# Pool row gathers: a filler memset after each indirect DMA, with its own SBUF buffer

A Trainium2 kernel in raw Bass, reviewed for correctness before it was run.

## The reference

~~~python
import numpy as np
import jax
import jax.numpy as jnp
def _softmax(x, axis=-1):
    return jax.nn.softmax(x, axis=axis)
def _gelu(x):
    return jax.nn.gelu(x, approximate=True)
def _silu(x):
    return jax.nn.silu(x)
def _sigmoid(x):
    return jax.nn.sigmoid(x)
def _layernorm(x, axis=-1, eps=1e-05):
    m = jnp.mean(x, axis=axis, keepdims=True)
    v = jnp.var(x, axis=axis, keepdims=True)
    return (x - m) / jnp.sqrt(v + eps)
def _scatter_add(tgt, idx, src, axis=0):
    return tgt.at[idx].add(src)
def _segment_sum(src, seg, n):
    return jax.ops.segment_sum(src, seg, n)
kernel_name = 'mk_gnn_resnorm_d2_gnn_r8_9bbbae'
def setup_inputs(seed: int=0):
    np.random.seed(seed)
    _w = jnp.asarray
    def _rec_inputs():
        import jax
        import jax.numpy as jnp
        _gk = jax.random.key(seed)
        x = -0.0003713 + 1 * jax.random.normal(jax.random.fold_in(_gk, 1), (12500, 128), jnp.float32)
        _s = jax.random.randint(jax.random.fold_in(_gk, 2), (100000,), 0, 12500, jnp.int32)
        _d = jax.random.randint(jax.random.fold_in(_gk, 3), (100000,), 0, 12500, jnp.int32)
        _loop = jnp.arange(12500, dtype=jnp.int32)
        src = jnp.concatenate([_s, _d, _loop])
        dst = jnp.concatenate([_d, _s, _loop])
        _o = jnp.argsort(dst, stable=True)
        src = src[_o]
        dst = dst[_o]
        edge_type_8 = jax.random.randint(jax.random.fold_in(_gk, 13), (212500,), 0, 8, jnp.int32)
        return (x, src, dst, edge_type_8)
    x, src, dst, edge_type_8 = _rec_inputs()
    def _L0_gnn_setup():
        import jax, jax.numpy as jnp
        import numpy as np
        N_ENT = 12500
        def _rgcn_layer(x, W, SW, b, src, dst, rel):
            xt = jnp.einsum('nd,rde->rne', x, W)
            msg = xt[rel, src]
            agg = jax.ops.segment_sum(msg, dst, num_segments=x.shape[0])
            return jax.nn.relu(agg + x @ SW + b)
        key = jax.random.key(seed)
        ks = jax.random.split(key, 8)
        d, R, E = (128, 8, 75000)
        scale = 1.0 / np.sqrt(d)
        return {'entity_emb': jax.random.normal(ks[0], (N_ENT, d), dtype=jnp.float32), 'w1': jax.random.normal(ks[1], (R, d, d), dtype=jnp.float32) * scale, 'sl1': jax.random.normal(ks[2], (d, d), dtype=jnp.float32) * scale, 'b1': jnp.zeros((d,), dtype=jnp.float32), 'w2': jax.random.normal(ks[3], (R, d, d), dtype=jnp.float32) * scale, 'sl2': jax.random.normal(ks[4], (d, d), dtype=jnp.float32) * scale, 'b2': jnp.zeros((d,), dtype=jnp.float32), 'edge_index': jax.random.randint(ks[5], (2, E), 0, N_ENT, dtype=jnp.int64), 'edge_type': jax.random.randint(ks[6], (E,), 0, R, dtype=jnp.int64)}
    _L0_gnn_all = _L0_gnn_setup()
    _L0_gnn_in = {k: v for k, v in _L0_gnn_all.items() if k in ('w1', 'sl1', 'b1', 'w2', 'sl2', 'b2')}
    del _L0_gnn_all
    def _L1_gnn_setup():
        import jax, jax.numpy as jnp
        import numpy as np
        N_NODES = 12500
        N_EDGES = 400000
        D_IN = 128
        D_HID = 128
        D_OUT = 128
        key = jax.random.key(seed)
        ks = jax.random.split(key, 7)
        x = jax.random.normal(ks[0], (N_NODES, D_IN), dtype=jnp.float32)
        src = jax.random.randint(ks[1], (N_EDGES,), 0, N_NODES, dtype=jnp.int32)
        dst = jax.random.randint(ks[2], (N_EDGES,), 0, N_NODES, dtype=jnp.int32)
        W1 = jax.random.normal(ks[3], (D_IN, D_HID), dtype=jnp.float32) * D_IN ** (-0.5)
        b1 = jax.random.normal(ks[4], (D_HID,), dtype=jnp.float32) * 0.01
        W2 = jax.random.normal(ks[5], (D_HID, D_OUT), dtype=jnp.float32) * D_HID ** (-0.5)
        b2 = jax.random.normal(ks[6], (D_OUT,), dtype=jnp.float32) * 0.01
        return {'x': x, 'src': src, 'dst': dst, 'W1': W1, 'b1': b1, 'W2': W2, 'b2': b2}
    _L1_gnn_all = _L1_gnn_setup()
    _L1_gnn_in = {k: v for k, v in _L1_gnn_all.items() if k in ('W1', 'b1', 'W2', 'b2')}
    del _L1_gnn_all
    return {'x': x, 'src': src, 'dst': dst, 'edge_type_8': edge_type_8, 'L0_gnn_w1': _L0_gnn_in['w1'], 'L0_gnn_sl1': _L0_gnn_in['sl1'], 'L0_gnn_b1': _L0_gnn_in['b1'], 'L0_gnn_w2': _L0_gnn_in['w2'], 'L0_gnn_sl2': _L0_gnn_in['sl2'], 'L0_gnn_b2': _L0_gnn_in['b2'], 'L1_gnn_W1': _L1_gnn_in['W1'], 'L1_gnn_b1': _L1_gnn_in['b1'], 'L1_gnn_W2': _L1_gnn_in['W2'], 'L1_gnn_b2': _L1_gnn_in['b2']}
def reference(x, src, dst, edge_type_8, L0_gnn_w1, L0_gnn_sl1, L0_gnn_b1, L0_gnn_w2, L0_gnn_sl2, L0_gnn_b2, L1_gnn_W1, L1_gnn_b1, L1_gnn_W2, L1_gnn_b2):
    import jax
    import jax.numpy as jnp
    def _L0_gnn_ref(entity_emb, w1, sl1, b1, w2, sl2, b2, edge_index, edge_type):
        import jax, jax.numpy as jnp
        import numpy as np
        N_ENT = 12500
        def _rgcn_layer(x, W, SW, b, src, dst, rel):
            xt = jnp.einsum('nd,rde->rne', x, W)
            msg = xt[rel, src]
            agg = jax.ops.segment_sum(msg, dst, num_segments=x.shape[0])
            return jax.nn.relu(agg + x @ SW + b)
        src, dst = (edge_index[0], edge_index[1])
        x = _rgcn_layer(entity_emb, w1, sl1, b1, src, dst, edge_type)
        x = _rgcn_layer(x, w2, sl2, b2, src, dst, edge_type)
        return x
    def _L1_gnn_ref(x, src, dst, W1, b1, W2, b2):
        import jax, jax.numpy as jnp
        import numpy as np
        N_NODES = 12500
        N_EDGES = 400000
        D_IN = 128
        D_HID = 128
        D_OUT = 128
        N = x.shape[0]
        deg = jax.ops.segment_sum(jnp.ones_like(dst, dtype=jnp.float32), dst, num_segments=N)
        d_invsqrt = jnp.maximum(deg, 1.0) ** (-0.5)
        d_invsqrt = d_invsqrt[:, None]
        feat = jax.nn.relu(x @ W1 + b1)
        h = feat * d_invsqrt
        agg = jax.ops.segment_sum(h[src], dst, num_segments=N)
        feat = feat - agg * d_invsqrt
        return feat @ W2 + b2
    edge_index = jnp.stack([src, dst])
    x = _layernorm(x + _L0_gnn_ref(x, L0_gnn_w1, L0_gnn_sl1, L0_gnn_b1, L0_gnn_w2, L0_gnn_sl2, L0_gnn_b2, edge_index, edge_type_8), axis=-1)
    x = _layernorm(x + _L1_gnn_ref(x, src, dst, L1_gnn_W1, L1_gnn_b1, L1_gnn_W2, L1_gnn_b2), axis=-1)
    return x
_drawn_inputs = setup_inputs
def setup_inputs(seed=0):
    import zlib
    import numpy as np
    out = dict(_drawn_inputs(seed))
    spreads = {'L0_gnn_b1': (0.0, 0.1), 'L0_gnn_b2': (0.0, 0.8)}
    factors = {'L1_gnn_b1': 8.0, 'L1_gnn_b2': 5.92}
    for name, (base, spread) in spreads.items():
        noise = np.random.default_rng([zlib.crc32(name.encode()), seed]).standard_normal(out[name].shape)
        drawn = base * np.exp(spread * noise) if base else spread * noise
        out[name] = jnp.asarray(drawn.astype(out[name].dtype))
    for name, factor in factors.items():
        out[name] = (out[name] * factor).astype(out[name].dtype)
    return out
~~~

## The kernel before

This version passed the check below.

Parts that the change does not touch are left out, as marked.

~~~python
import concourse.bass as bass
from concourse import mybir
from contextlib import ExitStack
F32 = mybir.dt.float32
I32 = mybir.dt.int32
BF16 = mybir.dt.bfloat16
U8 = mybir.dt.uint8
ALU = mybir.AluOpType
ACT = mybir.ActivationFunctionType
AX = mybir.AxisListType
P = 128
D = 128
N = 12500
E = 212500
NREL = 8
EPS = 1e-5
KG = 7
GN = 64
TN = 16
TK = TN * NREL
RING = 8
PAIR = 2
PR = RING // PAIR
PT = PAIR * KG
BUFS = 2
UN = RING * KG
TB = 119
NTB = 14
NT = TB * NTB
NG = NT // KG
IT = NG // RING
TILES = -(-E // P)
class Part:
    def __init__(self, at, tiles):
        self.at, self.tiles, self.groups = at, tiles, len(tiles)
        self.pairs = range(at, at + len(tiles) // PAIR)
    def of(self, h):
        return self.tiles[h - self.at * PAIR]
FULL = Part(0, [KG] * RING)
LEFT = Part(0, [min(KG, TILES - g * KG) for g in range(IT * RING, NG)])
LEFT_PARTS = [Part(0, LEFT.tiles[:PAIR]), Part(1, LEFT.tiles[PAIR:])]
ENDS = len(LEFT.pairs)
NGP = NG // PAIR
OFFS = 16
assert NT % KG == 0 and min(LEFT.tiles) > 0 and NG % PAIR == 0 and RING % PAIR == 0 and PR % BUFS == 0
assert LEFT.groups % PAIR == 0 and BUFS < ENDS < PR and PAIR == BUFS and PT <= OFFS
CH = 436
CB = 4
CP = CH // CB
LASTN = 256
LASTB = LASTN // P
HEAD = N - LASTN
LAG = 2
NCH = IT - LAG + 2
WIDE = HEAD - (NCH - 2) * CH
WIDEP = WIDE // CB
BANK = 512
NB = (NCH - 1) * CB + LASTB
NPAD = -(-N // P) * P
ACC = NPAD + GN
assert CH == CP * CB and CP <= WIDEP <= P and WIDE == WIDEP * CB and LASTN == LASTB * P
NODE_BITS = 5
NODES = 1 << NODE_BITS
COLS = GN // NODES + 1
SPOTS = COLS * NODES
DEG_COLS = NPAD // NODES
assert NPAD % NODES == 0
DEG_PARTS = 4
DEG_ROWS = DEG_COLS // DEG_PARTS
assert DEG_COLS % DEG_PARTS == 0 and DEG_ROWS <= P
SETS = 2
IOTA_BANK = 3
EARLY = [0, PT, PT + KG]
TURN = PR - 1
assert IT % SETS == 1 and PR == 4
assert LEFT_PARTS[1].at + len(LEFT_PARTS[1].pairs) == TURN and max(EARLY) <= PT + KG
class Chain:
    def __init__(self, eng, sem, base):
        self.eng, self.sem, self.base, self.n = eng, sem, base, 0
    def then(self, ins):
        ins.then_inc(self.sem, 1)
        self.n += 1
        self.eng.wait_ge(self.sem, self.base + self.n)
def gate(eng, passed):
    eng.sem_inc(passed, 1)
def bc_last(ap, n):
    return ap.unsqueeze(len(ap.shape)).broadcast_to([*ap.shape, n])
def build(nc, x, src, dst, rel, w1, sl1, b1, w2, sl2, b2, gw1, gb1, gw2, gb2, out):
    with ExitStack() as top:
        def sb(name, shape, dt=F32):
            return top.enter_context(nc.sbuf_tensor(name, shape, dt))
        def scratch(name, *shape):
            return nc.dram_tensor(name, shape, F32, kind="Internal").ap()
        x1_d, part_d, h_d = (scratch(n, N, D) for n in ("x1_d", "part_d", "h_d"))
        dinv_d = scratch("dinv_d", NPAD)
        c = Shared()
        c.W = [sb("w1s", [P, NREL, D]), sb("w2s", [P, NREL, D])]
        c.SL = [sb("sl1s", [P, D]), sb("sl2s", [P, D])]
        c.B = [sb("b1s", [P, 1]), sb("b2s", [P, 1])]
        c.GW = [sb("gw1s", [P, D]), sb("gw2s", [P, D])]
        c.GB = [sb("gb1s", [P, 1]), sb("gb2s", [P, D])]
        c.ident = sb("ident", [P, P])
        c.zeros_bf = sb("zeros_bf", [P, P], BF16)
        c.zeros = c.zeros_bf[:, 0:1].broadcast_to([P, BANK])
        c.one_bf = sb("one_bf", [P, 1], BF16)
        c.eps = sb("eps", [P, 1])
        c.src_i = sb("src_i", [P, NT + UN], I32)
        c.rows = sb("rows", [P, UN, D])
        c.idx = sb("idx", [P, SETS * UN], I32)
        c.node = sb("node", [P, NT])
        c.relf = sb("relf", [P, NT])
        c.lo_b = sb("lo_b", [P, NT])
        c.glo = sb("glo", [P, NG])
        c.key = sb("key", [P, NT])
        c.gs = sb("gs", [P, NG])
        c.off_i = sb("off_i", [1, NGP, OFFS], I32)
        c.gs_i = sb("gs_i", [1, RING + NG], I32)
        c.gs8 = sb("gs8", [1, NG])
        c.step_t, c.step_g, c.carry = sb("step_t", [P, 1]), sb("step_g", [P, 1]), sb("carry", [P, 1])
        c.found = sb("found", [NODES, DEG_COLS + COLS])
        c.deg = sb("deg", [DEG_ROWS, DEG_PARTS, NODES])
        c.dinv = sb("dinv", [P, NB])
        c.acc = sb("acc", [P, ACC])
        c.rounds_i = sb("rounds_i", [1, 2], I32)
        c.top = top
        c.passed = top.enter_context(nc.semaphore("passed"))
        c.over = top.enter_context(nc.semaphore("over"))
        c.psum = [top.enter_context(nc.psum_tensor(f"bank{i}", [P, BANK], F32)) for i in range(8)]
        c.iota = c.psum[IOTA_BANK][:, 0:TK]
        loads = [(c.W[0], w1.rearrange("r i o -> i r o")), (c.W[1], w2.rearrange("r i o -> i r o")),
                 (c.SL[0], sl1), (c.SL[1], sl2), (c.GW[0], gw1), (c.GW[1], gw2),
                 (c.B[0], b1.rearrange("(p a) -> p a", a=1)), (c.B[1], b2.rearrange("(p a) -> p a", a=1)),
                 (c.GB[0], gb1.rearrange("(p a) -> p a", a=1)), (c.GB[1], gb2.partition_broadcast(P))]
        c.early = early = Early(nc, top, c)
        last = Gathers(nc, top, c, "r3", h_d, 1, 2, 1, None)
        second = Gathers(nc, top, c, "r2", x1_d, 0, 1, PAIR, last)
        first = Gathers(nc, top, c, "r1", x, 0, 0, PAIR, second)
        with ExitStack() as ctx:
            prologue = Prologue(nc, ctx, c, early, Blocks(nc, ctx), (dst, src, rel), loads)
            tail = Tail1(nc, ctx, c, x, x1_d)
            one = relational_sum(nc, ctx, c, "r1", first, c.W[0], tail, prologue, None)
        with ExitStack() as ctx:
            tail = Tail2(nc, ctx, c, x, x1_d, part_d, h_d, dinv_d)
            two = relational_sum(nc, ctx, c, "r2", second, c.W[1], tail, None, early)
        with ExitStack() as ctx:
            tail = Tail3(nc, ctx, c, part_d, out)
            three = plain_sum(nc, ctx, c, last, tail, early)
        block = top.enter_context(nc.Block())
        @block.sync
        def _(sync):
            one.sync(sync)
            two.sync(sync)
            three.sync(sync)
        @block.scalar
        def _(act):
            one.scalar(act)
            two.scalar(act)
            three.scalar(act)
        @block.gpsimd
        def _(pool):
            one.gpsimd(pool)
            two.gpsimd(pool)
            three.gpsimd(pool)
        @block.tensor
        def _(pe):
            one.tensor(pe)
            two.tensor(pe)
            three.tensor(pe)
        @block.vector
        def _(dve):
            one.vector(dve)
            two.vector(dve)
            three.vector(dve)
class Shared:
    pass
class Programs:
    def __init__(self, sync, scalar, gpsimd, tensor, vector):
        self.sync, self.scalar, self.gpsimd, self.tensor, self.vector = sync, scalar, gpsimd, tensor, vector
class Blocks:
    def __init__(self, nc, ctx):
        def sb(name, shape, dt=F32):
            return ctx.enter_context(nc.sbuf_tensor(f"b_{name}", shape, dt))
        self.spot = sb("spot", [P, NT])
        self.gs_low, self.gs_block, self.gb_i = sb("gs_low", [P, NG], I32), sb("gs_block", [P, NG]), sb("gb_i", [1, NG], I32)
class Early:
    BATCH = CB
    def __init__(self, nc, top, c):
        def sb(name, shape, dt=F32):
            return top.enter_context(nc.sbuf_tensor(f"e_{name}", shape, dt))
        self.c, self.done = c, 0
        self.idx, self.src, self.kept = sb("idx", [P, max(EARLY)], I32), sb("src", [P, max(EARLY)]), sb("kept", [P, max(EARLY)])
        self.node = sb("node", [P, LASTB])
        self.chunk_in, self.spread, self.hot, self.found, self.fixed = (
            top.enter_context(nc.semaphore(f"e_{n}")) for n in ("chunk_in", "spread", "hot", "found", "fixed"))
        w = LASTB * BANK
        self.hots = [c.acc[:, b * w:(b + 1) * w].rearrange("p (a e) -> p a e", a=LASTB) for b in range(2)]
        self.chunk = c.acc[:, 2 * w:2 * w + LASTB * D].rearrange("p (a f) -> p a f", a=LASTB)
        self.used = 2 * w + LASTB * D
        self.spread_ps, self.found_ps = [c.psum[0], c.psum[1]], [c.psum[2], c.psum[5]]
    def prepare(self, dve, ch):
        ch.then(dve.tensor_copy(self.src[:, :], self.c.src_i[:, 0:max(EARLY)]))
        ch.then(dve.tensor_scalar(self.kept[:, :], self.src[:, :], float(HEAD), None, ALU.is_lt))
        ch.then(dve.tensor_scalar(self.idx[:, :], self.src[:, :], float(HEAD - 1), None, ALU.min))
    def of(self, g):
        tiles = range(EARLY[g.turns])
        return [tiles[t:t + self.BATCH] for t in tiles[::self.BATCH]], sum(-(-n // self.BATCH) for n in EARLY[:g.turns])
    def sync(self, sync, g):
        sync.dma_start(self.chunk, g.table[HEAD:N, :].rearrange("(p a) f -> p a f", a=LASTB)
                       ).then_inc(self.chunk_in, 16)
    def pe(self, pe, g):
        batches, before = self.of(g)
        def spread(b):
            if b >= 2:
                pe.wait_ge(self.hot, before + b - 1)
            for j, t in enumerate(batches[b]):
                mm = pe.matmul(self.spread_ps[b % 2][:, j * P:(j + 1) * P], self.src[:, t:t + 1].broadcast_to([P, P]),
                               self.c.ident[:, :], start=True, stop=True)
            mm.then_inc(self.spread, 1)
        for b in range(2):
            spread(b)
        pe.wait_ge(self.chunk_in, 16 * g.turns)
        for b, tiles in enumerate(batches):
            pe.wait_ge(self.hot, before + b + 1)
            if b >= 2:
                pe.wait_ge(self.fixed, before + b - 1)
            for j in range(len(tiles)):
                for a in range(LASTB):
                    mm = pe.matmul(self.found_ps[b % 2][:, j * P:(j + 1) * P], self.hots[b % 2][:, a, j * P:(j + 1) * P],
                                   self.chunk[:, a, :], start=(a == 0), stop=(a == LASTB - 1))
            mm.then_inc(self.found, 1)
            if b + 2 < len(batches):
                spread(b + 2)
        pe.wait_ge(self.fixed, before + len(batches))
    def dve(self, dve, g):
        batches, before = self.of(g)
        def hot(b):
            n = len(batches[b]) * P
            dve.wait_ge(self.spread, before + b + 1)
            if b >= 2:
                dve.wait_ge(self.found, before + b - 1)
            for a in range(LASTB):
                ins = dve.tensor_scalar(self.hots[b % 2][:, a, 0:n], self.spread_ps[b % 2][:, 0:n],
                                        self.node[:, a:a + 1], None, ALU.is_equal)
            ins.then_inc(self.hot, 1)
        for b in range(2):
            hot(b)
        for b, tiles in enumerate(batches):
            dve.wait_ge(self.found, before + b + 1)
            for j, t in enumerate(tiles):
                if t % KG == 0 or j == 0:
                    dve.wait_ge(g.landed[t // KG], KG * 16)
                row = self.c.rows[:, g.place(t), :]
                ins = dve.scalar_tensor_tensor(row, row, self.kept[:, t:t + 1], self.found_ps[b % 2][:, j * P:(j + 1) * P],
                                               ALU.mult, ALU.add)
            ins.then_inc(self.fixed, 1)
            if b + 2 < len(batches):
                hot(b + 2)
    def zero(self, act, g, zeroed):
        batches, before = self.of(g)
        zero(act, self.c, self.c.acc[:, self.used:]).then_inc(zeroed, 1)
        act.wait_ge(self.fixed, before + len(batches))
        zero(act, self.c, self.c.acc[:, 0:self.used]).then_inc(zeroed, 1)
class Prologue:
    def __init__(self, nc, ctx, c, early, blocks, edges, loads):
        def sb(name, shape, dt=F32):
            return ctx.enter_context(nc.sbuf_tensor(f"p_{name}", shape, dt))
        def sem(name):
            return c.top.enter_context(nc.semaphore(f"p_{name}"))
# ... lines 269 to 288 left out
    CONSTS = 10
    BANKS = -(-NTB // 4)
    DST, SRC, REL = range(3)
    EARLY_BANK = 7
# ... lines 293 to 470 left out
def window_columns(dve, c, ch, gs, start, t2):
# ... lines 472 to 475 left out
    ch.then(dve.scalar_tensor_tensor(
        c.off_i[:, :, 0:PT].rearrange("o p (j k) -> o p j k", k=KG),
        t2[0:1, :].rearrange("o (p j k) -> o p j k", j=PAIR, k=KG), float(NREL),
        bc_last(by_pair(c.gs8[:, :]), KG), ALU.mult, ALU.subtract))
    ch.then(dve.tensor_scalar(c.gs_i[:, RING:], gs[0:1, :], float(NPAD), None, ALU.min))
    ch.then(dve.tensor_tensor(t2[:, :], c.node[:, :], t2[:, :], ALU.subtract))
def node_blocks(dve, c, ch, gs, b):
    ch.then(dve.tensor_copy(b.gs_low[:, :], gs[:, :]))
    ch.then(dve.tensor_scalar(b.gs_low[:, :], b.gs_low[:, :], NODES - 1, None, ALU.bitwise_and))
    ch.then(dve.tensor_copy(b.gs_block[:, :], b.gs_low[:, :]))
    ch.then(dve.tensor_tensor(b.gs_block[:, :], gs[:, :], b.gs_block[:, :], ALU.subtract))
    ch.then(dve.tensor_scalar(b.gb_i[:, :], b.gs_block[0:1, :], 1.0 / NODES, float(DEG_COLS), ALU.mult, ALU.min))
    ch.then(dve.tensor_tensor(by_group(b.spot), by_group(c.node), bc_last(b.gs_block[:, :], KG), ALU.subtract))
def windows(dve, c, ch, t, blocks):
    t1, t2 = t
    n = ch.n
    ch.then(dve.tensor_scalar(c.gs[:, :], c.glo[:, :], c.step_g[:, 0:1], None, ALU.add))
    if blocks:
        spot = blocks.spot
        node_blocks(dve, c, ch, c.gs, blocks)
        ch.then(dve.tensor_tensor(by_group(t1), by_group(c.node), bc_last(c.gs[:, :], KG), ALU.subtract))
        ch.then(dve.tensor_scalar(t2[:, :], t1[:, :], 0.0, None, ALU.is_ge))
        ch.then(dve.scalar_tensor_tensor(t2[:, :], t1[:, :], float(GN), t2[:, :], ALU.is_lt, ALU.mult))
        ch.then(dve.scalar_tensor_tensor(spot[:, :], spot[:, :], 1.0, t2[:, :], ALU.add, ALU.mult))
        ch.then(dve.tensor_scalar(c.carry[:, :], c.step_t[:, :], FAR, -1.0, ALU.mult, ALU.add))
        ch.then(dve.tensor_scalar(spot[:, :], spot[:, :], c.carry[:, 0:1], None, ALU.add))
    ch.then(dve.tensor_tensor(by_group(t1), by_group(c.lo_b), bc_last(c.gs[:, :], KG), ALU.max))
    ch.then(dve.tensor_scalar(t1[:, :], t1[:, :], c.step_t[:, 0:1], None, ALU.add))
    window_columns(dve, c, ch, c.gs, t1, t2)
    ch.then(dve.tensor_tensor(t1[:, :], c.node[:, :], t1[:, :], ALU.is_ge))
    ch.then(dve.scalar_tensor_tensor(t2[:, :], t2[:, :], float(NREL), c.relf[:, :], ALU.mult, ALU.add))
    ch.then(dve.scalar_tensor_tensor(t2[:, :], t2[:, :], 1.0, t1[:, :], ALU.add, ALU.mult))
    ch.then(dve.tensor_scalar(c.key[:, :], t2[:, :], -1.0, None, ALU.add))
    ch.then(dve.tensor_scalar(c.step_t[:, :], c.step_t[:, :], float(TN), None, ALU.add))
    ch.then(dve.tensor_scalar(c.carry[:, :], c.step_t[:, :], float(GN), float(GN), ALU.is_ge, ALU.mult))
    ch.then(dve.tensor_tensor(c.step_t[:, :], c.step_t[:, :], c.carry[:, :], ALU.subtract))
    ch.then(dve.tensor_tensor(c.step_g[:, :], c.step_g[:, :], c.carry[:, :], ALU.add))
    assert ch.n - n == window_steps(blocks)
def window_steps(blocks):
    return 28 if blocks else 16
FAR = 1048576.0
class Chunk:
    def __init__(self, q, k, m, s=0, p=CP, b=CB, at=None):
        self.k, self.m, self.s, self.p, self.b, self.n = k, m, s, p, b, b * p
        self.last = s == 1
        self.i = q if self.last else q * (NCH - 1) + k
        self.free = m + 1 - s
        self.cols = bass.ds(k * CH if at is None else at, self.n)
        self.blocks = bass.ds(k * CB, b)
def last_two(q):
    m = q * NCH + (NCH - 2)
    return [Chunk(q, NCH - 2, m, 0, WIDEP, CB, HEAD - WIDE), Chunk(q, NCH - 1, m + 1, 1, P, LASTB, HEAD)]
def by_pass(eng, q, full, left, early, late):
    with eng.Fori(0, LAG) as i:
        full(i, None)
    with eng.Fori(LAG, IT) as i:
        k = eng.snap(i - LAG)
        full(i, Chunk(q, k, eng.snap(q * NCH + k)))
    two = last_two(q)
    early(eng, two[0])
    left(None)
    early(eng, two[1])
    for part, chunk in zip(LEFT_PARTS, two):
        left(part)
        late(eng, chunk)
def nothing(*_):
    pass
def rounds_of(eng, c, which, most):
    return eng.value_load(c.rounds_i[0:1, which:which + 1], min_val=1, max_val=most)
def halves(part, h):
    tiles = part.of(h)
    return (tiles + 1) // 2 if part is not FULL and h >= (ENDS - 1) * PAIR else tiles
class Gathers:
    def __init__(self, nc, top, c, tag, table, which, turns, incs, then):
        def sem(name):
            return top.enter_context(nc.semaphore(f"{tag}_{name}"))
        self.c, self.table, self.which, self.incs = c, table, which, incs
        self.most = N // GN + 2 if which else 4 * (N // GN + 1) + 1
        self.turns, self.then = turns, then
        self.rests = (0,) if then is None else (0, PR // 2)
        self.landed = [sem(f"landed{h}") for h in range(RING + PAIR)]
        assert [s.num - self.landed[0].num for s in self.landed] == list(range(RING + PAIR))
        self.cleared = sem("cleared")
        self.idx_ready = sem("idx_ready")
        self.summed = sem("summed")
    def place(self, s):
        p, t = divmod(s, PT)
        return (p + self.turns * TURN) % PR * PT + t
    def start(self, pe):
        pe.sem_inc(self.summed, self.incs * PR)
    def pairs_summed(self, q, i, p):
        return q * (self.incs * NGP) + (i * (self.incs * PR) + self.incs * (p + 1))
    def hand_over(self, act, rounds):
        act.wait_ge(self.idx_ready, rounds * ((IT + 1) * PR) + PR)
        act.sem_inc(self.then.idx_ready, PR)
    def begin(self, eng):
        if self.turns:
            eng.wait_ge(self.c.over, self.turns)
            gate(eng, self.c.passed)
    def put(self, act, p, i):
        at = (i & 1) * UN + p * PT
        act.copy(self.c.idx[:, bass.ds(at, PT)], self.c.src_i[:, bass.ds(i * UN + p * PT, PT)]).then_inc(self.idx_ready, 1)
    def take(self, act, p, q, i):
        act.wait_ge(self.idx_ready, (q * (IT + 1) + i - 1) * PR + p + 1)
        act.wait_ge(self.summed, self.pairs_summed(q, i - 1, p))
        self.put(act, p, i)
    def again(self, act, q):
        act.wait_ge(self.summed, q * (self.incs * NGP) + self.incs * (NGP + PR))
        for p in range(PR):
            act.wait_ge(self.idx_ready, ((q + 1) * (IT + 1) - 1) * PR + p + 1)
            self.put(act, p, 0)
    def early(self, pool, rounds, stored):
        then, tiles = self.then, EARLY[self.then.turns]
        last, free = TURN, IT
        if tiles > PT:
            last, free = 0, IT + 1
        pool.wait_ge(self.summed, rounds * (self.incs * NGP) + self.incs * (free * PR + last + 1 - NGP))
        pool.wait_ge(stored, rounds * NCH)
        gate(pool, self.c.passed)
        for t in range(tiles):
            pool.indirect_dma_start(
                out=self.c.rows[:, then.place(t), :], out_offset=None, in_=then.table[0:HEAD, :],
                in_offset=bass.IndirectOffsetOnAxis(ap=self.c.early.idx[:, t:t + 1], axis=0)
            ).then_inc(then.landed[t // KG], 16)
    def breathe(self, pool, i, p):
        pool.wait_ge(self.landed[p * PAIR - 1 if p else RING - 1], (i + 1 if p else i) * (KG * 16))
        gate(pool, self.c.passed)
    def run(self, pool, ready, stored):
        def iteration(q, i, part, set_of, skip=0, first=False):
            at = set_of * UN
            for p in part.pairs:
                if (p + 1) * PT <= skip:
                    continue
                pool.wait_ge(self.idx_ready, (q * (IT + 1) + i) * PR + p + 1)
                pool.wait_ge(self.summed, self.pairs_summed(q, i, p))
                gate(pool, self.c.passed)
                if p in self.rests and not (p == 0 and first):
                    self.breathe(pool, i, p)
                for h in range(p * PAIR, (p + 1) * PAIR):
                    for k in range(part.of(h)):
                        s, slot = h * KG + k, h if k < halves(part, h) else RING + h % PAIR
                        if s < skip:
                            continue
                        pool.indirect_dma_start(
                            out=self.c.rows[:, self.place(s), :], out_offset=None, in_=self.table[:, :],
                            in_offset=bass.IndirectOffsetOnAxis(ap=self.c.idx[:, at + s:at + s + 1], axis=0)
                        ).then_inc(self.landed[slot], 16)
        def one_round(q, skip=0):
            iteration(q, 0, FULL, 0, skip, True)
            with pool.Fori(0, IT // SETS) as n:
                i = pool.snap(n * SETS)
                iteration(q, i + 1, FULL, 1)
                iteration(q, i + 2, FULL, 0)
            iteration(q, IT, LEFT, 1)
        self.begin(pool)
        pool.sem_inc(self.cleared, 1)
        one_round(0, EARLY[self.turns])
        if ready is not None:
            pool.wait_ge(ready, 1)
            gate(pool, self.c.passed)
        rounds = rounds_of(pool, self.c, self.which, self.most)
        with pool.If(rounds > 1):
            with pool.Fori(1, rounds) as q:
                pool.wait_ge(self.summed, q * (self.incs * NGP) + self.incs * PR)
                gate(pool, self.c.passed)
                landed = range(self.landed[0].num, self.landed[0].num + len(self.landed))
                pool.dma_reset(landed)
                pool.sem_clear(landed)
                pool.sem_inc(self.cleared, 1)
                one_round(q)
        pool.end_ifs()
        if self.then is not None:
            self.early(pool, rounds, stored)
    def wait_rows(self, pe, part, h, i, k):
        tiles, half = part.of(h), halves(part, h)
        if k == 0:
            pe.wait_ge(self.landed[h], (i * KG + half) * 16)
        elif k == half:
            pe.wait_ge(self.landed[RING + h % PAIR], (tiles - half) * 16)
def relational_sum(nc, ctx, c, tag, g, W, tail, prologue, early):
    def sb(name, shape, dt=F32):
        return ctx.enter_context(nc.sbuf_tensor(f"{tag}_{name}", shape, dt))
    def sem(name):
        return c.top.enter_context(nc.semaphore(f"{tag}_{name}"))
    most, summed = g.most, g.summed
    S = sb("S", [P, BUFS, PT, TK])
    agg = sb("agg", [P, RING, GN, NREL])
    t = [S[:, :, :, :].rearrange("p b k n -> p (b k n)")[:, 0:NT],
           agg[:, :, :, :].rearrange("p h n r -> p (h n r)")[:, 0:NT]]
    counts = prologue is not None
    hot = sb("hot", [P, BUFS, PT, SPOTS], BF16) if counts else None
    placed = sb("placed", [P, BUFS, PAIR, SPOTS], BF16) if counts else None
    hot_ready = sem("hot_ready")
    agg_out = sem("agg_out")
    mixed = sem("mixed")
    added = sem("added")
    cleaned = sem("cleaned")
    counted = sem("counted")
    tallied = sem("tallied")
    steps, table_steps = sem("steps"), sem("table_steps")
    zeroed, zeros = prologue.zeroed if prologue else sem("zeroed"), 2
    agg_ps, mix_ps, cnt_ps = c.psum[0:2], c.psum[2], c.psum[5][0:NODES, 0:PAIR * COLS]
    NIT = 1 + IT + ENDS
    blocks = prologue and prologue.blocks
    def sync(sync):
        g.begin(sync)
        if prologue:
            prologue.sync(sync)
        else:
            early.sync(sync, g)
        tail.start_sync(sync)
        chunks_by(sync, c, g, tail, rounds_of(sync, c, 0, most))
        sync.sem_inc(c.over, 1)
    def scalar(act):
        g.begin(act)
        if prologue:
            prologue.act(act)
        tail.start_act(act)
        if early:
            early.zero(act, g, zeroed)
        rounds = rounds_of(act, c, 0, most)
        with act.Fori(0, rounds) as q:
            act.wait_ge(hot_ready, q * NGP + 1)
            act.wait_ge(mixed, q * NIT + 1)
            gate(act, c.passed)
            zero(act, c, agg[:, :, :, :].rearrange("p h n r -> p (h n r)")).then_inc(cleaned, 1)
            def take_out(n, groups):
                for h in groups:
                    act.wait_ge(summed, n + (h + 1 + RING))
                    act.copy(agg[:, h, :, :], agg_ps[h % BUFS][:, :].rearrange("p (n r) -> p n r", r=NREL)
                             ).then_inc(agg_out, 1)
            def full(i, ch):
                n = act.snap(q * NG + i * RING)
                for p in range(PR):
                    g.take(act, p, q, i + 1)
                act.wait_ge(mixed, q * NIT + i + 2)
                take_out(n, range(2 * PAIR))
                if ch is not None:
                    tail.act_root(act, ch)
                take_out(n, range(2 * PAIR, RING))
            def left(part):
                if part is not None:
                    act.wait_ge(mixed, q * NIT + (IT + 2))
                    take_out(act.snap(q * NG + IT * RING), range(part.at * PAIR, part.at * PAIR + part.groups))
            by_pass(act, q, full, left, nothing, tail.act_root)
            g.again(act, q)
        g.hand_over(act, rounds)
    def gpsimd(pool):
        if prologue:
            prologue.pool(pool)
        g.run(pool, prologue and prologue.ready, tail.stored)
    def tensor(pe):
        g.begin(pe)
        g.start(pe)
        pe.sem_inc(mixed, 1)
        tail.start_pe(pe)
        if prologue:
            prologue.pe(pe, g.idx_ready)
        else:
            early.pe(pe, g)
        rounds = rounds_of(pe, c, 0, most)
        with pe.Fori(0, rounds) as q:
            pe.wait_ge(hot_ready, q * NGP + 1)
            pe.wait_ge(g.cleared, q + 1)
            pe.wait_ge(cleaned, q + 1)
            gate(pe, c.passed)
            def mix(j, n, first, groups):
                pe.wait_ge(agg_out, n + BUFS)
                pe.wait_ge(added, q * NIT + j + 1)
                for r in range(NREL):
                    mm = pe.matmul(mix_ps[:, 0:groups * GN], W[:, r, :], agg[:, first:first + groups, :, r],
                                   start=(r == 0), stop=(r == NREL - 1))
                mm.then_inc(mixed, 1)
            def pair(i, part, n, np, p, between=None):
                pb = p % BUFS
                _, offs = nc.values_load_multi_w_load_instructions(
                    c.off_i[0:1, bass.ds(i * PR + p, 1), :], engines=bass.OrderedEngineSet([pe.engine]),
                    min_val=0, max_val=(GN - TN) * NREL, skip_runtime_bounds_check_because="clamped on the chip")
                for j in range(PAIR):
                    h = p * PAIR + j
                    if j == 1 and between is not None:
                        between()
                    pe.wait_ge(agg_out, n + (h + 1))
                    pe.matmul(agg_ps[j][:, :], c.zeros_bf[:, :], c.zeros, start=True, stop=False,
                              skip_group_check=True)
                    if j == 0:
                        pe.wait_ge(hot_ready, np + (p + 1))
                        if counts:
                            pe.wait_ge(tallied, np + (p + 1))
                            for of in range(PAIR):
                                for b in range(COLS):
                                    at = of * COLS + b
                                    mm = pe.matmul(cnt_ps[:, at:at + 1],
# ... lines 769 to 805 left out
    def vector(dve):
# ... lines 807 to 822 left out
        def one_hot(p, q, i, ch):
            b = p % BUFS
            at = bass.ds(i * UN + p * PT, PT)
            dve.wait_ge(summed, g.pairs_summed(q, i, p - BUFS + PR))
            if counts:
                ch.then(dve.tensor_tensor(hot[:, b, :, :], spots.unsqueeze(1).broadcast_to([P, PT, SPOTS]),
                                          bc_last(blocks.spot[:, at], SPOTS), ALU.is_equal))
                with nc.allow_low_precision("counts of at most KG"):
                    dve.tensor_reduce(placed[:, b, :, :], hot[:, b, :, :].rearrange("p (j k) n -> p j n k", k=KG), AX.X,
                                      ALU.add)
            dve.tensor_tensor(S[:, b, :, :], c.iota[:, :].unsqueeze(1).broadcast_to([P, PT, TK]),
                              bc_last(c.key[:, at], TK), ALU.is_equal).then_inc(hot_ready, 1)
        spots = c.iota[:, 0:SPOTS]
# ... lines 836 to 922 left out
def plain_sum(nc, ctx, c, g, tail, early):
    tag = "r3"
    def sb(name, shape, dt=F32):
        return ctx.enter_context(nc.sbuf_tensor(f"{tag}_{name}", shape, dt))
    def sem(name):
        return c.top.enter_context(nc.semaphore(f"{tag}_{name}"))
    most, summed = g.most, g.summed
    S = sb("S", [P, BUFS, PT, GN])
# ... lines 931 to 985 left out
    def vector(dve):
# ... lines 987 to 993 left out
        def one_hot(p, q, i):
            dve.wait_ge(summed, g.pairs_summed(q, i, p - BUFS + PR))
            dve.tensor_tensor(
                S[:, p % BUFS, :, :], c.iota[:, 0:GN].unsqueeze(1).broadcast_to([P, PT, GN]),
                bc_last(c.key[:, bass.ds(i * UN + p * PT, PT)], GN), ALU.is_equal).then_inc(hot_ready, 1)
        per_table = 4
        with dve.Fori(0, rounds) as q:
# ... lines 1001 to 1097 left out
class Sets:
# ... lines 1099 to 1106 left out
    def sb(self, name, shape):
        return self.ctx.enter_context(self.nc.sbuf_tensor(f"{self.tag}_{name}", shape, F32))
    def sem(self, name):
        return self.c.top.enter_context(self.nc.semaphore(f"{self.tag}_{name}"))
    def sems(self, name):
        return [self.sem(f"{name}{s}") for s in range(2)]
class Tail1:
    def __init__(self, nc, ctx, c, x, x1_d):
# ... lines 1115 to 1123 left out
        last = c.psum[7][:, 0:LASTB * P]
        self.PT = self.PS = [c.psum[6], last]
        self.PO = [c.psum[4], last]
    def start_sync(self, sync):
# ... lines 1128 to 1140 left out
    def pe_a(self, pe, ch):
        pe.wait_ge(self.x_in[ch.s], rows_in(ch))
        turn_rows(pe, ch, self.PT[ch.s], self.xr[ch.s], self.c.ident).then_inc(self.x_turned, 1)
    def pe_b(self, pe, ch):
        pe.wait_ge(self.xT_done, ch.m + 1)
# ... lines 1146 to 1170 left out
    def dve_a(self, dve, ch):
        dve.wait_ge(self.x_turned, ch.m + 2)
        dve.tensor_copy(self.xT[ch.s][:, 0:ch.n], self.PT[ch.s][:, 0:ch.n]).then_inc(self.xT_done, 1)
    def dve_b(self, dve, ch):
        dve.wait_ge(self.selfed, ch.m + 1)
# ... lines 1176 to 1189 left out
class Tail2:
    def __init__(self, nc, ctx, c, x, x1_d, part_d, h_d, dinv_d):
# ... lines 1192 to 1208 left out
        last = c.psum[7][:, 0:LASTB * P]
        self.PT = self.PS = [c.psum[6], last]
        self.PO = self.PF = self.PV = [c.psum[4], last]
        self.PZ = self.PH = [c.psum[5], c.psum[5][:, 0:LASTB * P]]
# ... lines 1213 to 1242 left out
    def pe_a(self, pe, ch):
        pe.wait_ge(self.x1_in[ch.s], rows_in(ch))
        turn_rows(pe, ch, self.PT[ch.s], self.x1r[ch.s], self.c.ident).then_inc(self.x_turned, 1)
    def pe_b(self, pe, ch):
        pe.wait_ge(self.xT_done, ch.m + 1)
# ... lines 1248 to 1299 left out
    def dve_a(self, dve, ch):
        dve.wait_ge(self.x_turned, ch.m + 2)
        dve.tensor_copy(self.xT[ch.s][:, 0:ch.n], self.PT[ch.s][:, 0:ch.n]).then_inc(self.xT_done, 1)
    def dve_b(self, dve, ch):
        c = self.c
# ... lines 1305 to 1422 left out
_INS = ['x', 'src', 'dst', 'edge_type_8', 'L0_gnn_w1', 'L0_gnn_sl1', 'L0_gnn_b1', 'L0_gnn_w2', 'L0_gnn_sl2',
        'L0_gnn_b2', 'L1_gnn_W1', 'L1_gnn_b1', 'L1_gnn_W2', 'L1_gnn_b2']
def kernel(**inputs):
# ... lines 1426 to 1431 left out
    for name in _INS:
        a = _np.ascontiguousarray(inputs[name])
        arrays[f"in_{name}_dram"] = a
        args.append(nc.dram_tensor(f"in_{name}_dram", a.shape, _mybir.dt.from_np(a.dtype), kind="ExternalInput").ap())
    o = nc.dram_tensor("out_0_dram", (N, D), _mybir.dt.float32, kind="ExternalOutput").ap()
# ... lines 1437 to 1440 left out
~~~

## The change

The change paces the row gathers that the Pool engine issues in all three passes. After each `indirect_dma_start` in `Gathers.run`, Pool clears a 128-column strip of a new scratch tensor `c.pause`, so descriptors go out with a short gap between them. The scratch holds `PT` strips, so each gather of a pair has its own. Nothing reads the strips, and results and semaphore counts stay as they were.

~~~diff
--- before.py
+++ after.py
@@ -116,8 +116,9 @@
         c.off_i = sb("off_i", [1, NGP, OFFS], I32)
         c.gs_i = sb("gs_i", [1, RING + NG], I32)
         c.gs8 = sb("gs8", [1, NG])
         c.step_t, c.step_g, c.carry = sb("step_t", [P, 1]), sb("step_g", [P, 1]), sb("carry", [P, 1])
+        c.pause = sb("pause", [P, PT, P])
         c.found = sb("found", [NODES, DEG_COLS + COLS])
         c.deg = sb("deg", [DEG_ROWS, DEG_PARTS, NODES])
         c.dinv = sb("dinv", [P, NB])
         c.acc = sb("acc", [P, ACC])
@@ -619,8 +620,9 @@
                         pool.indirect_dma_start(
                             out=self.c.rows[:, self.place(s), :], out_offset=None, in_=self.table[:, :],
                             in_offset=bass.IndirectOffsetOnAxis(ap=self.c.idx[:, at + s:at + s + 1], axis=0)
                         ).then_inc(self.landed[slot], 16)
+                        pool.memset(self.c.pause[:, s % PT, :], 0.0)
         def one_round(q, skip=0):
             iteration(q, 0, FULL, 0, skip, True)
             with pool.Fori(0, IT // SETS) as n:
                 i = pool.snap(n * SETS)
~~~

## The check

The check is the build for the chip, then a run in the instruction-level simulator with its race detector on. The run must end, and the outputs must be finite and agree with the reference within bounds. The ways it can end:

A. it passes
B. a data race: two accesses to the same memory (SBUF, PSUM or DRAM) that nothing orders, a PSUM bank conflict among them
C. a semaphore race: a wait that different increments can meet, or an increment or clear that is not ordered with a wait and can change what the wait sees
D. deadlock or hang: instructions wait on each other for ever, whether the build finds the cycle, the simulator stops, or the run times out
E. NaN or inf turns up in an output or on the way
F. wrong values: finite, but they differ from the reference by more than the check allows
G. a read of memory that was never written or still holds another tile's data, or an access out of bounds
H. the build refuses the kernel: no space, an operand or instruction that the hardware rules do not allow, or a check of the builder such as low-precision accumulation
I. the chip stops the program with an error

## The review, before the run

**What is added.** There is one SBUF tensor, `c.pause = sb("pause", [P, PT, P])`, and one instruction after every gather, `pool.memset(self.c.pause[:, s % PT, :], 0.0)`. The memset carries no `then_inc`, and no other engine names `pause`.

**Data path.** `rows`, `idx`, `key`, `S` and `acc` are not touched by the memset. The strip is never read, so no stale value, NaN or changed sum can come from it. Index `s % PT` lies in 0..13 and the tensor has 14 strips, so there is no access out of bounds. fp32 memset into SBUF is legal on Pool, and PSUM is not involved.

**Semaphores.** `landed`, `summed`, `idx_ready`, `cleared` and `passed` get the same increments as before. The waits before the gathers are closed by `gate(pool, self.c.passed)`. The memset comes after that gate and after a DMA, so no pending wait moves onto it. No new wait exists, so no new cycle can form. The round clear through `dma_reset` and `sem_clear` covers only `landed`.

**Space.** The strip costs 14*128*4 = 7168 bytes per partition.
- The visible persistent tensors come to about 139 KB: `acc` 50432, `rows` 28672, four `[P, NT]` floats 26656, `W` 8192, `off_i` 7616, `src_i` 6888, and smaller ones.
- The first pass adds `S` 14336, `agg` 16384, `hot` 5376, `placed` 768 and `Blocks` 9520.
- With `pause` this is about 192.5 KB of roughly 213 KB usable, according to the Trainium skill's SBUF page.
- About 20 KB remains for `Prologue` and `Tail1`, whose buffers are not shown. It probably fits, but this is not closed.

**Strip reuse, the least trusted place.** Pair `p` covers `s = 14p .. 14p+13`, so each full pair writes strips 0..13 again. The memset after `s = 0` and the one after `s = 14` write the same bytes.

Between them Pool executes `wait_ge(self.idx_ready, ...)`, `wait_ge(self.summed, ...)` and the gate.
- `idx_ready` is incremented by the ScalarE copies or the initial handoff, not by the memset.
- `summed` is pre-credited: `start` adds `incs * PR` = 8. In iteration 0, pair 1 needs `pairs_summed(0, 0, 1)` = 4, which can hold before the first memset is even issued.
- In steady state that wait proves that pair `p` of the previous iteration, four pairs back, was consumed. It says nothing about the pair just issued.
- `gate` is a `sem_inc` by Pool itself. The Trainium skill's PSUM page says such sequencer instructions wait for dispatch of earlier work, not for its completion.
- `breathe` waits on `landed` only at pairs 0 and 2, or at pair 0 alone in the last pass. It concerns DMAs, and the memset after the pair's last DMA has no later DMA ahead of that wait.

So two Pool writes to one strip are separated by program order alone. Elsewhere VectorE does not lean on that for dependent work: `Chain.then` waits on its own semaphore after each step. The visible reuses of `S`, `agg` and `hots` pass through a consumer's semaphore first.

The defence is that each Q7 core owns its partitions and runs its queue in order, so write-after-write is harmless in value. The kernel also trusts in-order completion, since often only the last of several instructions carries an increment. If the detector accepts same-engine writes on that ground, the version passes. If it demands completion before the next conflicting access starts, it reports the pair at `s = 0` and `s = 14` in the first iteration. A semaphore on the memset, waited on before strip reuse, would settle it.

**Time.** There are about 1,661 short memsets per round in each pass, which makes the run slower but not endless.

Chances: A 35%, B 47%, C 2%, D 2%, E 0.5%, F 0.5%, G 1%, H 11%, I 1%.

Forecast: B

## The result

The version failed with a data race.

~~~text
RaceCondition: Single-core race (core 0)
WRITE(pause) without proper synchronization with prior op WRITE(pause) which is Pool instruction #12, but this WRITE is only synchronized with Pool instructions through #7.
Prior Instruction I-1588 :  PL Memset out=[dt.float32@pause_set:[[1792, 128], [1, 128]]] mode=Const constant=0 
Current Instruction I-1647 :  PL Memset out=[dt.float32@pause_set:[[1792, 128], [1, 128]]] mode=Const constant=0 
~~~

## The repair

A later version passed the same check. Against the failing version:

~~~diff
--- before.py
+++ after.py
@@ -111,19 +111,18 @@
         c.relf = sb("relf", [P, NT])
         c.lo_b = sb("lo_b", [P, NT])
         c.glo = sb("glo", [P, NG])
         c.key = sb("key", [P, NT])
         c.gs = sb("gs", [P, NG])
         c.off_i = sb("off_i", [1, NGP, OFFS], I32)
         c.gs_i = sb("gs_i", [1, RING + NG], I32)
         c.gs8 = sb("gs8", [1, NG])
         c.step_t, c.step_g, c.carry = sb("step_t", [P, 1]), sb("step_g", [P, 1]), sb("carry", [P, 1])
-        c.pause = sb("pause", [P, PT, P])
         c.found = sb("found", [NODES, DEG_COLS + COLS])
         c.deg = sb("deg", [DEG_ROWS, DEG_PARTS, NODES])
         c.dinv = sb("dinv", [P, NB])
         c.acc = sb("acc", [P, ACC])
         c.rounds_i = sb("rounds_i", [1, 2], I32)
         c.top = top
         c.passed = top.enter_context(nc.semaphore("passed"))
         c.over = top.enter_context(nc.semaphore("over"))
         c.psum = [top.enter_context(nc.psum_tensor(f"bank{i}", [P, BANK], F32)) for i in range(8)]
@@ -604,30 +603,29 @@
     def run(self, pool, ready, stored):
         def iteration(q, i, part, set_of, skip=0, first=False):
             at = set_of * UN
             for p in part.pairs:
                 if (p + 1) * PT <= skip:
                     continue
                 pool.wait_ge(self.idx_ready, (q * (IT + 1) + i) * PR + p + 1)
                 pool.wait_ge(self.summed, self.pairs_summed(q, i, p))
                 gate(pool, self.c.passed)
-                if p in self.rests and not (p == 0 and first):
+                if p > 0 if first else p in self.rests:
                     self.breathe(pool, i, p)
                 for h in range(p * PAIR, (p + 1) * PAIR):
                     for k in range(part.of(h)):
                         s, slot = h * KG + k, h if k < halves(part, h) else RING + h % PAIR
                         if s < skip:
                             continue
                         pool.indirect_dma_start(
                             out=self.c.rows[:, self.place(s), :], out_offset=None, in_=self.table[:, :],
                             in_offset=bass.IndirectOffsetOnAxis(ap=self.c.idx[:, at + s:at + s + 1], axis=0)
                         ).then_inc(self.landed[slot], 16)
-                        pool.memset(self.c.pause[:, s % PT, :], 0.0)
         def one_round(q, skip=0):
             iteration(q, 0, FULL, 0, skip, True)
             with pool.Fori(0, IT // SETS) as n:
                 i = pool.snap(n * SETS)
                 iteration(q, i + 1, FULL, 1)
                 iteration(q, i + 2, FULL, 0)
             iteration(q, IT, LEFT, 1)
         self.begin(pool)
         pool.sem_inc(self.cleared, 1)
~~~

## Which parts matter

Each of these was run through the same check:

- only the part of the repair at lines 613 to 613 (from `if p in self.rests and not (p == 0 and first):`) of the failing version: failed with a data race, as before
- only the part of the repair at lines 624 to 624 (from `pool.memset(self.c.pause[:, s % PT, :], 0.0)`) of the failing version: passed the check

## Why

The line at fault is the added `pool.memset(self.c.pause[:, s % PT, :], 0.0)`. It writes a strip of `pause` after every gather issued in `Gathers.run` and carries no `then_inc`. No other instruction names `pause`, so no other engine waits for a strip to be finished.

`PT` is `PAIR * KG` = 14. A full pair `p` issues `s` from `14p` to `14p + 13`, so `s % PT` returns to strip 0 at the start of the next pair. In the first pass `EARLY[0]` is 0 and nothing is skipped. The first repeated write in program order is therefore the memset after `s = 14` in pair 1, against the one after `s = 0` in pair 0.

Between those two memsets Pool passes these steps:

- `pool.wait_ge(self.idx_ready, (q * (IT + 1) + i) * PR + p + 1)` counts index preparation, done elsewhere.
- `pool.wait_ge(self.summed, self.pairs_summed(q, i, p))` needs 2 * (1 + 1) = 4. `start` has already credited `self.incs * PR` = 8, so this wait depends on no gather of this pass.
- `gate` is Pool's own `sem_inc`, which waits for no earlier memset to complete.
- `breathe` is not reached, because 1 is not in `self.rests`, which is `(0, PR // 2)` = (0, 2).

None of these is reached through the completion of an earlier memset. The tool says this in numbers: the prior write is "Pool instruction #12", and the later one "is only synchronized with Pool instructions through #7". For these two Pool memsets the detector did not accept issue order in place of an observed completion. This is not a statement about every engine: the matmuls in `mix` write the same `mix_ps` bytes one after another with no wait between them, and that code passed.

Both printed instructions are Pool memsets on `pause_set` with a row step of 1792 = 14 * 128. The message names neither strip nor trip. The low number #12 fits the early pair worked out above but does not prove it. How Pool's instructions are numbered, and which instruction #7 is, the evidence does not settle.

The part runs decide the repair. Deleting the memset alone, at line 624, passed. This cures the fault, since the only instruction that touches `pause` is gone; it also gives up the filler writes that were meant to space the gathers. The deletion of `c.pause = sb("pause", [P, PT, P])` is tidying: the run of line 624 alone kept the tensor and passed, which also shows that its 7168 bytes per partition fit.

The change at line 613, `if p > 0 if first else p in self.rests:`, has no part in the cure. It adds `breathe` before more pairs of iteration 0, and alone it still failed with a data race. `breathe` waits on `landed`, which DMA completions raise and memsets do not.

That run does not settle whether a `landed` wait could ever cover an earlier memset. After the change, pair 1 of later iterations still has no `breathe`, and the run's message is not printed.

Keeping the memset with its own semaphore, and waiting on it before a strip is written again, is another possible repair (not run).

## On a chip

Harm on a chip is not to be expected: both writes put 0.0 into the same bytes and no instruction reads `pause`, so their order cannot show in any result. The Trainium skill's GPSIMD Engine Reference adds that each Q7 core keeps to its own 16 partitions in every instruction, so both writes to a partition come from the same core. This rests on the code and that page; no chip run is shown.

## The review in hindsight

The forecast was right. The deciding step was to go through every wait between `s = 0` and `s = 14` and ask whose increments feed it: `summed` was "pre-credited", 8 against a need of 4, and `gate` is Pool's own `sem_inc`.

One argument on the other side was weak: "The kernel also trusts in-order completion, since often only the last of several instructions carries an increment." That idiom has a wait on the last instruction, and the wait covers those before it. In `hot`, for example, the unsignalled instructions also write different slices `a`. Where the idiom does have overlapping writes with no observed completion between them, as in the matmuls into `mix_ps`, they are accumulations on TensorE; the printed code has no such example on Pool, which was the question. It was thin support for A.

The 11% on H came from the unclosed SBUF total. The run that kept the tensor and passed shows that it fits.

## What to carry to other kernels

When filler or scratch writes are added, count when the same bytes are written again and look for a wait fed by the earlier write's own completion. Program order on Pool did not satisfy this detector, even for two memsets of the same constant that nothing reads. A wait already present in the loop helps only if its increments come from the completion of the instruction to be covered, or from something that follows that completion; pre-credited counts, and an engine's own `sem_inc` with no wait or drain for that completion before it, do not show it.
